# First full version of the GNN message-passing and layer-norm kernel: on-chip edge bucketing, gather and one-hot aggregation, and a pipelined tensor-product update in raw Bass

A Trainium2 kernel in raw Bass, reviewed for correctness before it was run.

## The reference

~~~python
import numpy as np
import jax
import jax.numpy as jnp
def _softmax(x, axis=-1):
    return jax.nn.softmax(x, axis=axis)
def _gelu(x):
    return jax.nn.gelu(x, approximate=True)
def _silu(x):
    return jax.nn.silu(x)
def _sigmoid(x):
    return jax.nn.sigmoid(x)
def _layernorm(x, axis=-1, eps=1e-05):
    m = jnp.mean(x, axis=axis, keepdims=True)
    v = jnp.var(x, axis=axis, keepdims=True)
    return (x - m) / jnp.sqrt(v + eps)
def _scatter_add(tgt, idx, src, axis=0):
    return tgt.at[idx].add(src)
def _segment_sum(src, seg, n):
    return jax.ops.segment_sum(src, seg, n)
kernel_name = 'mk_gnn_resnorm_d1_gnn_r8_cabb2d'
def setup_inputs(seed: int=0):
    np.random.seed(seed)
    _w = jnp.asarray
    def _rec_inputs():
        import jax
        import jax.numpy as jnp
        _gk = jax.random.key(seed)
        x = -0.0005121 + 1.001 * jax.random.normal(jax.random.fold_in(_gk, 1), (6250, 160), jnp.float32)
        _s = jax.random.randint(jax.random.fold_in(_gk, 2), (100000,), 0, 6250, jnp.int32)
        _d = jax.random.randint(jax.random.fold_in(_gk, 3), (100000,), 0, 6250, jnp.int32)
        _loop = jnp.arange(6250, dtype=jnp.int32)
        src = jnp.concatenate([_s, _d, _loop])
        dst = jnp.concatenate([_d, _s, _loop])
        _o = jnp.argsort(dst, stable=True)
        src = src[_o]
        dst = dst[_o]
        edge_attr_4 = 0.000735704 + 1.0001 * jax.random.normal(jax.random.fold_in(_gk, 11), (206250, 4), jnp.float32)
        node_vec1 = -0.00719938 + 0.999885 * jax.random.normal(jax.random.fold_in(_gk, 13), (6250, 1), jnp.float32)
        return (x, src, dst, edge_attr_4, node_vec1)
    x, src, dst, edge_attr_4, node_vec1 = _rec_inputs()
    def _L0_gnn_setup():
        import jax, jax.numpy as jnp
        import numpy as np
        N = 2500
        E = 80000
        INV_SQRT3 = 0.5773502691896258
        INV8 = 0.125
        INV_SQRT32 = 0.17677669529663687
        INV64 = 0.015625
        INV32 = 0.03125
        INV_SQRT2048 = 0.022097086912079608
        key = jax.random.key(seed)
        ks = jax.random.split(key, 16)
        f32 = jnp.float32
        return {'node_features': jax.random.normal(ks[0], (N, 160), f32), 'edge_index': jax.random.randint(ks[1], (2, E), 0, N), 'edge_attr_tensor': jax.random.normal(ks[2], (E, 4), f32), 'node_attr_scalar_raw': jax.random.normal(ks[3], (N, 1), f32), 'Wm_ss': jax.random.normal(ks[4], (64, 64), f32), 'Wm_vv': jax.random.normal(ks[5], (32, 64), f32), 'Wm_sv': jax.random.normal(ks[6], (64, 32), f32), 'Wm_vs': jax.random.normal(ks[7], (32, 32), f32), 'Lm_s': jax.random.normal(ks[8], (64, 64), f32), 'Lm_v': jax.random.normal(ks[9], (32, 32), f32), 'Wu_ss': jax.random.normal(ks[10], (64, 64, 64), f32), 'Wu_vv': jax.random.normal(ks[11], (32, 32, 64), f32), 'Wu_sv': jax.random.normal(ks[12], (64, 32, 32), f32), 'Wu_vs': jax.random.normal(ks[13], (32, 64, 32), f32), 'Lu_s': jax.random.normal(ks[14], (64, 64), f32), 'Lu_v': jax.random.normal(ks[15], (32, 32), f32)}
    _L0_gnn_all = _L0_gnn_setup()
    _L0_gnn_in = {k: v for k, v in _L0_gnn_all.items() if k in ('Wm_ss', 'Wm_vv', 'Wm_sv', 'Wm_vs', 'Lm_s', 'Lm_v', 'Wu_ss', 'Wu_vv', 'Wu_sv', 'Wu_vs', 'Lu_s', 'Lu_v')}
    del _L0_gnn_all
    return {'x': x, 'src': src, 'dst': dst, 'edge_attr_4': edge_attr_4, 'node_vec1': node_vec1, 'L0_gnn_Wm_ss': _L0_gnn_in['Wm_ss'], 'L0_gnn_Wm_vv': _L0_gnn_in['Wm_vv'], 'L0_gnn_Wm_sv': _L0_gnn_in['Wm_sv'], 'L0_gnn_Wm_vs': _L0_gnn_in['Wm_vs'], 'L0_gnn_Lm_s': _L0_gnn_in['Lm_s'], 'L0_gnn_Lm_v': _L0_gnn_in['Lm_v'], 'L0_gnn_Wu_ss': _L0_gnn_in['Wu_ss'], 'L0_gnn_Wu_vv': _L0_gnn_in['Wu_vv'], 'L0_gnn_Wu_sv': _L0_gnn_in['Wu_sv'], 'L0_gnn_Wu_vs': _L0_gnn_in['Wu_vs'], 'L0_gnn_Lu_s': _L0_gnn_in['Lu_s'], 'L0_gnn_Lu_v': _L0_gnn_in['Lu_v']}
def reference(x, src, dst, edge_attr_4, node_vec1, L0_gnn_Wm_ss, L0_gnn_Wm_vv, L0_gnn_Wm_sv, L0_gnn_Wm_vs, L0_gnn_Lm_s, L0_gnn_Lm_v, L0_gnn_Wu_ss, L0_gnn_Wu_vv, L0_gnn_Wu_sv, L0_gnn_Wu_vs, L0_gnn_Lu_s, L0_gnn_Lu_v):
    import jax
    import jax.numpy as jnp
    def _L0_gnn_ref(node_features, edge_index, edge_attr_tensor, node_attr_scalar_raw, Wm_ss, Wm_vv, Wm_sv, Wm_vs, Lm_s, Lm_v, Wu_ss, Wu_vv, Wu_sv, Wu_vs, Lu_s, Lu_v):
        import jax, jax.numpy as jnp
        import numpy as np
        N = 2500
        E = 80000
        INV_SQRT3 = 0.5773502691896258
        INV8 = 0.125
        INV_SQRT32 = 0.17677669529663687
        INV64 = 0.015625
        INV32 = 0.03125
        INV_SQRT2048 = 0.022097086912079608
        n = node_features.shape[0]
        e = edge_attr_tensor.shape[0]
        row, col = (edge_index[0], edge_index[1])
        r_vec = edge_attr_tensor[:, :3]
        dist = edge_attr_tensor[:, 3:4]
        xj = node_features[col]
        s = xj[:, :64]
        v = xj[:, 64:].reshape(e, 32, 3)
        m0 = s @ Wm_ss * dist * INV8 + jnp.einsum('eui,ei->eu', v, r_vec) @ Wm_vv * (INV_SQRT3 * INV_SQRT32)
        m1 = (s @ Wm_sv)[:, :, None] * r_vec[:, None, :] * INV8 + jnp.einsum('eui,uw->ewi', v, Wm_vs) * dist[:, :, None] * INV_SQRT32
        m0 = m0 + s @ Lm_s * INV8
        m1 = m1 + jnp.einsum('eui,uw->ewi', v, Lm_v) * INV_SQRT32
        msg = jnp.concatenate([m0, m1.reshape(e, 96)], axis=-1)
        agg = jax.ops.segment_sum(msg, row, num_segments=n)
        a0 = agg[:, :64]
        a1 = agg[:, 64:].reshape(n, 32, 3)
        xs = node_features[:, :64]
        xv = node_features[:, 64:].reshape(n, 32, 3)
        u0 = jnp.einsum('nu,nv,uvw->nw', xs, a0, Wu_ss) * INV64 + jnp.einsum('nui,nvi,uvw->nw', xv, a1, Wu_vv) * (INV_SQRT3 * INV32)
        u1 = jnp.einsum('nu,nvi,uvw->nwi', xs, a1, Wu_sv) * INV_SQRT2048 + jnp.einsum('nui,nv,uvw->nwi', xv, a0, Wu_vs) * INV_SQRT2048
        u0 = u0 + xs @ Lu_s * INV8
        u1 = u1 + jnp.einsum('nui,uw->nwi', xv, Lu_v) * INV_SQRT32
        upd = jnp.concatenate([u0, u1.reshape(n, 96)], axis=-1)
        return node_features + upd
    edge_index = jnp.stack([src, dst])
    x = _layernorm(x + _L0_gnn_ref(x, edge_index, edge_attr_4, node_vec1, L0_gnn_Wm_ss, L0_gnn_Wm_vv, L0_gnn_Wm_sv, L0_gnn_Wm_vs, L0_gnn_Lm_s, L0_gnn_Lm_v, L0_gnn_Wu_ss, L0_gnn_Wu_vv, L0_gnn_Wu_sv, L0_gnn_Wu_vs, L0_gnn_Lu_s, L0_gnn_Lu_v), axis=-1)
    return x
_drawn_inputs = setup_inputs
def setup_inputs(seed=0):
    import zlib
    import numpy as np
    out = dict(_drawn_inputs(seed))
    spreads = {}
    factors = {}
    for name, (base, spread) in spreads.items():
        noise = np.random.default_rng([zlib.crc32(name.encode()), seed]).standard_normal(out[name].shape)
        drawn = base * np.exp(spread * noise) if base else spread * noise
        out[name] = jnp.asarray(drawn.astype(out[name].dtype))
    for name, factor in factors.items():
        out[name] = (out[name] * factor).astype(out[name].dtype)
    return out
~~~

## The kernel

A first version; none has passed the check yet.

The kernel sorts the 206250 edges into buckets of 128 destination rows. It counts edges per bucket, takes prefix sums on TensorE and scatters six-word records into a padded DRAM table. Each 512-record group then gathers node features, forms edge products and sums them per row by one-hot matmuls, and the group's result is added to its bucket in SBUF. A second pass takes 128-node blocks through message weights, bilinear products, a Gram-matrix term, the residual and layer norm. All five engines run ahead of one another under hand-written semaphores.

~~~python
from contextlib import ExitStack
import concourse.bass as bass
from concourse import mybir
P = 128
LANE = 4
SUPER = P * LANE
SHIFT = SUPER.bit_length() - 1
BITS = P.bit_length() - 1
STEP = 13
CHUNKS = 4
REC = 6
RING = 4
S, V = 64, 32
D = S + 3 * V
SR, VR = 2 * D, 2 * D + 3 * S
SUMS = VR + V
SUMS_A = 2 * D
BANK = 512
ZSS, ZU = S * S // BANK, V * V // BANK
ZALL = ZSS + 2 * ZU
ZRING = 4
RED = ZSS + ZU - 1
REGION = 16592
EPS = 1e-5
INV_SQRT3, INV8, INV_SQRT32 = 0.5773502691896258, 0.125, 0.17677669529663687
INV64, INV32, INV_SQRT2048 = 0.015625, 0.03125, 0.022097086912079608
ALU = mybir.AluOpType
ACT = mybir.ActivationFunctionType
F32, BF16 = mybir.dt.float32, mybir.dt.bfloat16
I32, U32, U16 = mybir.dt.int32, mybir.dt.uint32, mybir.dt.uint16
AX_X = mybir.AxisListType.X
ds = bass.ds
def spread(ap, axis, n):
    ap = ap.unsqueeze(axis)
    shape = list(ap.shape)
    shape[axis] = n
    return ap.to_broadcast(shape)
def gnn_kernel(nc, x, src, dst, attr, node_vec, Wm_ss, Wm_vv, Wm_sv, Wm_vs, Lm_s, Lm_v,
               Wu_ss, Wu_vv, Wu_sv, Wu_vs, Lu_s, Lu_v, out):
    N, E = x.shape[0], src.shape[0]
    NB = -(-N // P)
    NK = NB + 1 + (NB + 1) % 2
    NU = NB + NB % 2
    NX = NU + 1
    NTAIL = N - (NB - 1) * P
    unit = CHUNKS * STEP * (1 if CHUNKS % 2 == 0 else 2)
    COLS = -(-(-(-E // P)) // unit) * unit
    CHUNK = COLS // CHUNKS
    STEPS = COLS // STEP
    CSTEPS = STEPS // CHUNKS
    FULL = E // COLS
    REST = E - FULL * COLS
    assert FULL == P - 1 and 0 < REST < COLS and NX <= NK + 1
    GROUPS = -(-(P * COLS // SUPER + NK) // RING) * RING
    assert GROUPS <= BANK
    SLOTS = GROUPS * SUPER
    table = nc.dram_tensor("edge_table", (SLOTS, REC), F32, kind="Internal").ap()
    groups_of_table = table.rearrange("(q p j) w -> q p (j w)", p=P, j=LANE)
    ctx = ExitStack()
    with ctx:
        def sb(name, shape, dt=F32):
            return ctx.enter_context(nc.sbuf_tensor(name, shape, dt))
        def sem(name):
            return ctx.enter_context(nc.semaphore(name))
        xall = sb("xall", [P, NX, D])
        sums = sb("sums", [P, NK + 1, SUMS])
        ident = sb("ident", [P, P])
        iota = sb("iota", [P, P])
        group_bucket = sb("group_bucket", [P, GROUPS], I32)
        region = sb("region", [P, REGION])
        place = [0]
        def carve(shape, dt=F32):
            n = 1
            for d in shape:
                n *= d
            words = n if dt in (F32, I32, U32) else -(-n // 2)
            v = region[:, place[0]:place[0] + words]
            place[0] += -(-words // 8) * 8
            assert place[0] <= REGION, place[0]
            if dt is not F32:
                v = v.bitcast(dt)[:, 0:n]
            if len(shape) == 2:
                v = v.rearrange("p (a b) -> p a b", b=shape[1])
            if len(shape) == 3:
                v = v.rearrange("p (a b c) -> p a b c", b=shape[1], c=shape[2])
            return v
        row_i = carve([COLS], I32)
        col_i = carve([COLS], I32)
        attr_s = carve([COLS, 4])
        block_b = carve([COLS], BF16)
        slot = carve([COLS])
        ones_row = carve([CHUNK])
        same = [carve([CHUNK], U16) for _ in range(2)]
        scan = [carve([CHUNK]) for _ in range(2)]
        junk = slot.bitcast(BF16)[:, 0:COLS]
        FILL = GROUPS // 4 * LANE // 4
        empty = carve([FILL, REC])
        bucket_no = carve([NK])
        count = carve([NK])
        total_i = carve([NK], I32)
        groups_f = carve([NK])
        first_group = carve([NK])
        before = carve([NK])
        ones_mat = carve([P])
        lower = carve([P])
        first_col = carve([1])
        group_no = carve([GROUPS])
        started = carve([GROUPS])
        stage_rec = [carve([STEP, REC]) for _ in range(2)]
        stage_slot = [carve([STEP], I32) for _ in range(2)]
        place[0] = 0
        rec = [carve([LANE, REC]) for _ in range(RING)]
        xg = [carve([LANE, D]) for _ in range(RING)]
        xd = [carve([LANE, D]) for _ in range(RING)]
        xr = [carve([LANE, 3 * S + V]) for _ in range(RING)]
        hot = [carve([LANE, P]) for _ in range(RING)]
        vprod = [carve([LANE, 3 * V]) for _ in range(RING)]
        place[0] = 0
        w_ss = carve([S * S // 2])
        w_u1 = carve([V * V])
        w_vv = carve([V * V // P, S])
        w_msg = [carve([D]) for _ in range(6)]
        w_lin = [carve([D]) for _ in range(2)]
        blk_sum = carve([SUMS])
        blk_x = [carve([D]) for _ in range(2)]
        flip = [carve([2 * BANK]) for _ in range(2)]
        agg = [carve([D]) for _ in range(2)]
        a0_t = [carve([P]) for _ in range(2)]
        gram = carve([V * V])
        gram_t = [carve([BANK]) for _ in range(2)]
        gtmp = carve([V * V])
        rr = carve([D])
        y1 = carve([D])
        y2 = carve([D])
        stats = carve([6])
        moments = carve([2])
        std = carve([1])
        rstd = carve([1])
        at = place[0]
        prod_ss = [carve([BANK]) for _ in range(2)]
        prod_u = carve([3 * (BANK // V) * 2 * V])
        place[0] = at
        raw_ss = carve([S * S // 2])
        raw_u1 = carve([V * V])
        psum = ctx.enter_context(nc.psum_tensor("psum", [P, 8, BANK], F32))
        s_passed = sem("wait_passed")
        s_pad = sem("edge_pads_cleared")
        s_edges = sem("edges_loaded")
        s_attr = sem("attributes_loaded")
        s_x = sem("x_loaded")
        s_const = sem("constants_ready")
        s_empty = sem("empty_records_ready")
        s_table = sem("table_cleared")
        s_v = sem("vector_chain")
        s_count = sem("edges_counted")
        s_prefix = sem("prefixes_ready")
        s_start = sem("group_starts_ready")
        s_startT = sem("group_starts_turned")
        s_began = sem("started_ready")
        s_gb = sem("group_buckets_summed")
        s_slots = sem("slots_ready")
        s_scan = sem("scan_chain")
        s_staged = sem("records_staged")
        s_scattered = [sem(f"records_scattered{h}") for h in range(2)]
        s_sums0 = sem("sums_cleared")
        s_rec = [sem(f"records_loaded{r}") for r in range(RING)]
        s_xg = [sem(f"x_gathered{r}") for r in range(RING)]
        s_xd = sem("x_times_dist_ready")
        s_vp = sem("v_products_ready")
        s_xr = sem("edge_features_ready")
        s_grp = sem("group_summed")
        s_free = sem("group_buffers_free")
        s_w = sem("weights_cleared")
        s_wload = sem("weights_loaded")
        s_wready = sem("weights_ready")
        s_blk = sem("block_staged")
        s_t = sem("block_turned")
        s_tt = sem("turned_block_copied")
        s_ag = sem("messages_summed")
        s_agc = sem("messages_copied")
        s_a0 = sem("a0_turned")
        s_a0c = sem("a0_turned_copied")
        s_z = sem("product_bank_ready")
        s_zfree = sem("product_banks_free")
        s_red = sem("products_reduced")
        s_g = sem("gram_chain")
        s_gt = sem("gram_turned")
        s_gtc = sem("gram_turned_copied")
        s_u = sem("update_summed")
        s_y = sem("update_chain")
        s_var = sem("variance_ready")
        s_std = sem("deviation_ready")
        s_done = sem("block_done")
        s_store = sem("stored")
        CONSTS = 8
        block = ctx.enter_context(nc.Block())
        def weight_loads():
            for h in range(2):
                yield raw_ss[h * S:h * S + S, :].rearrange("p (v w) -> p v w", v=S), Wu_ss[:, :, h * V:h * V + V]
            yield raw_u1[0:S, :], Wu_sv.rearrange("u v w -> u (v w)")
            yield raw_u1[S:P, :].rearrange("p (u w) -> p u w", w=V), Wu_vs.rearrange("u v w -> v u w")
            yield w_vv, Wu_vv.rearrange("u v w -> (u v) w").rearrange("(c p) w -> p c w", p=P)
            yield w_msg[0][0:S, 0:S], Lm_s
            yield w_msg[2][0:S, 0:S], Wm_ss
            for i in range(2):
                yield w_msg[4][S * i:S * i + S, S + V * i:S + V * i + V], Wm_sv
            yield w_msg[5][0:S, S + 2 * V:D], Wm_sv
            yield w_msg[5][S:S + V, 0:S], Wm_vv
            yield w_lin[0][0:S, 0:S], Lu_s
            for i in range(3):
                c = slice(S + V * i, S + V * i + V)
                yield w_msg[1][i:3 * V:3, c], Lm_v
                yield w_msg[3][i:3 * V:3, c], Wm_vs
                yield w_lin[1][i:3 * V:3, c], Lu_v
        WLOADS = len(list(weight_loads()))
        @block.sync
        def _(sp):
            sp.wait_ge(s_pad, 1)
            for tile_, dram in ((row_i, src), (col_i, dst)):
                sp.dma_start(tile_[0:FULL, :], dram[0:FULL * COLS].rearrange("(p t) -> p t", t=COLS)).then_inc(s_edges, 16)
                sp.dma_start(tile_[FULL:P, 0:REST], dram[FULL * COLS:E].rearrange("(p t) -> p t", p=1)).then_inc(s_edges, 16)
            sp.dma_start(attr_s[0:FULL, :, :], attr[0:FULL * COLS, :].rearrange("(p t) w -> p t w", t=COLS)).then_inc(s_attr, 16)
            sp.dma_start(attr_s[FULL:P, 0:REST, :], attr[FULL * COLS:E, :].rearrange("(p t) w -> p t w", p=1)).then_inc(s_attr, 16)
            sp.wait_ge(s_empty, 3)
            rows = SLOTS // P
            flat = table.rearrange("(p r) w -> p r w", r=rows)
            for c in range(rows // FILL):
                sp.dma_start(flat[:, c * FILL:(c + 1) * FILL, :], empty).then_inc(s_table, 16)
            sp.wait_ge(s_const, CONSTS)
            sp.dma_start(xall[:, 0:NB - 1, :], x[0:(NB - 1) * P, :].rearrange("(b p) d -> p b d", p=P)).then_inc(s_x, 16)
            sp.dma_start(xall[0:NTAIL, NB - 1, :], x[(NB - 1) * P:N, :]).then_inc(s_x, 16)
            for h in range(2):
                sp.wait_ge(s_scattered[h], 16 * STEP * (STEPS // 2))
            with sp.Fori(0, GROUPS // RING) as i:
                for r in range(RING):
                    sp.wait_ge(s_free, i * RING + r + 1)
                    sp.dma_start(rec[r].rearrange("p j w -> p (j w)"),
                                 groups_of_table[ds(i * RING + r, 1)].rearrange("q p f -> (q p) f")).then_inc(s_rec[r], 16)
            sp.wait_ge(s_w, 1)
            with nc.allow_non_contiguous_dma(reason="small weights"):
                for to, frm in weight_loads():
                    sp.dma_start(to, frm).then_inc(s_wload, 16)
            pairs = NU // 2
            with sp.Fori(0, pairs - 1) as i:
                sp.wait_ge(s_done, 2 * i + 2)
                sp.dma_start(out[ds(i * 2 * P, 2 * P), :].rearrange("(b p) d -> p b d", p=P),
                             xall[:, ds(i * 2, 2), :]).then_inc(s_store, 16)
            sp.wait_ge(s_done, NU)
            stores = pairs - 1
            for b in range(NU - 2, NB):
                n = min(P, N - b * P)
                sp.dma_start(out[b * P:b * P + n, :], xall[0:n, b, :]).then_inc(s_store, 16)
                stores += 1
            sp.wait_ge(s_store, 16 * stores)
        @block.gpsimd
        def _(pool):
            g = nc.gpsimd
            g.iota(iota[:, :], [[1, P]], base=0, channel_multiplier=0, allow_small_or_imprecise_dtypes=True).then_inc(s_const, 1)
            g.iota(bucket_no, [[1, NK]], base=0, channel_multiplier=0, allow_small_or_imprecise_dtypes=True).then_inc(s_const, 1)
            g.iota(group_no, [[1, GROUPS]], base=0, channel_multiplier=0, allow_small_or_imprecise_dtypes=True).then_inc(s_const, 1)
            g.memset(ones_mat, 1.0).then_inc(s_const, 1)
            g.memset(ones_row, 1.0).then_inc(s_const, 1)
            pool.wait_ge(s_const, 5)
            g.affine_select(out=lower, in_=ones_mat, pattern=[[1, P]], compare_op=ALU.is_gt, fill=0.0,
                            base=0, channel_multiplier=-1).then_inc(s_const, 1)
            g.affine_select(out=ident[:, :], in_=ones_mat, pattern=[[1, P]], compare_op=ALU.is_equal, fill=0.0,
                            base=0, channel_multiplier=-1).then_inc(s_const, 1)
            g.memset(xall[:, NB - 1:NX, :], 0.0).then_inc(s_const, 1)
            pool.wait_ge(s_table, 16 * (SLOTS // P // FILL))
            with pool.Fori(0, STEPS // 2) as i:
                for h in range(2):
                    pool.wait_ge(s_staged, i * 2 + h + 1)
                    pool.sem_inc(s_passed, 1)
                    for j in range(STEP):
                        g.indirect_dma_start(
                            out=table, out_offset=bass.IndirectOffsetOnAxis(ap=stage_slot[h][:, j:j + 1].bitcast(U32), axis=0),
                            in_=stage_rec[h][:, j, :], in_offset=None).then_inc(s_scattered[h], 16)
            with pool.Fori(0, GROUPS // RING) as i:
                for r in range(RING):
                    pool.wait_ge(s_rec[r], i * 16 + 16)
                    pool.sem_inc(s_passed, 1)
                    for j in range(LANE):
                        g.indirect_dma_start(
                            out=xg[r][:, j, :], out_offset=None, in_=x,
                            in_offset=bass.IndirectOffsetOnAxis(ap=rec[r][:, j, 4:5].bitcast(U32), axis=0)).then_inc(s_xg[r], 16)
            with pool.Fori(0, NU // 2) as i:
                for p in range(2):
                    pool.wait_ge(s_agc, i * 2 + p + 1)
                    pool.wait_ge(s_gt, i * 4 + 2 * p)
                    xv = blk_x[p][:, S:D].rearrange("p (u i) -> p u i", i=3)
                    a1 = agg[p][:, S:D].rearrange("p (i v) -> p i v", i=3)
                    gm, gt = gram.rearrange("p (u v) -> p u v", v=V), gtmp.rearrange("p (u v) -> p u v", v=V)
                    n = i * 10 + p * 5
                    for c in range(3):
                        to = gt if c else gm
                        if c == 2:
                            pool.wait_ge(s_g, n + 3)
                        g.tensor_tensor(to, spread(xv[:, :, c], 2, V), spread(a1[:, c, :], 1, V), ALU.mult).then_inc(s_g, 1)
                        if c:
                            pool.wait_ge(s_g, n + 2 * c)
                            g.tensor_tensor(gm, gm, gt, ALU.add).then_inc(s_g, 1)
        @block.scalar
        def _(act):
            a = nc.scalar
            act.wait_ge(s_attr, 32)
            act.wait_ge(s_edges, 64)
            with act.Fori(0, STEPS // 2) as i:
                for h in range(2):
                    m = i * 2 + h
                    cols = ds(i * 2 * STEP + h * STEP, STEP)
                    act.wait_ge(s_slots, m + 1)
                    act.wait_ge(s_scattered[h], i * 16 * STEP)
                    a.activation(stage_rec[h][:, :, 0:4], attr_s[:, cols, :], ACT.Copy)
                    a.activation(stage_rec[h][:, :, 4].bitcast(I32), col_i[:, cols], ACT.Copy)
                    a.activation(stage_rec[h][:, :, 5], row_i[:, cols], ACT.Copy)
                    a.activation(stage_slot[h], slot[:, cols], ACT.Copy).then_inc(s_staged, 1)
            with act.Fori(0, GROUPS // RING) as i:
                for r in range(RING):
                    act.wait_ge(s_xg[r], i * 16 * LANE + 16 * LANE)
                    for j in range(LANE):
                        last = a.activation(xd[r][:, j, :], xg[r][:, j, :], ACT.Copy, scale=rec[r][:, j, 3:4])
                    last.then_inc(s_xd, 1)
            act.wait_ge(s_wload, 16 * WLOADS)
            a.activation(w_ss.rearrange("p (w v) -> p w v", v=S), raw_ss.rearrange("p (v w) -> p w v", w=V), ACT.Copy, scale=INV64)
            a.activation(w_u1.rearrange("p (w v) -> p w v", v=V), raw_u1.rearrange("p (v w) -> p w v", w=V), ACT.Copy,
                         scale=INV_SQRT2048)
            a.activation(w_vv, w_vv, ACT.Copy, scale=INV_SQRT3 * INV32)
            for k, rows, factor in ((0, slice(0, S), INV8), (1, slice(0, 3 * V), INV_SQRT32), (2, slice(0, S), INV8),
                                    (3, slice(0, 3 * V), INV_SQRT32), (4, slice(0, P), INV8), (5, slice(0, S), INV8),
                                    (5, slice(S, S + V), INV_SQRT3 * INV_SQRT32)):
                a.activation(w_msg[k][rows, :], w_msg[k][rows, :], ACT.Copy, scale=factor)
            a.activation(w_lin[0][0:S, :], w_lin[0][0:S, :], ACT.Copy, scale=INV8)
            a.activation(w_lin[1][0:3 * V, :], w_lin[1][0:3 * V, :], ACT.Copy, scale=INV_SQRT32).then_inc(s_wready, 1)
            act.wait_ge(s_x, 32)
            def ahead(b, p, first=False):
                if not first:
                    act.wait_ge(s_done, b - 1)
                act.wait_ge(s_t, b)
                a.activation(blk_sum, sums[:, ds(b, 1), :].rearrange("p o c -> p (o c)"), ACT.Copy)
                a.activation(blk_x[p], xall[:, ds(b, 1), :].rearrange("p o c -> p (o c)"), ACT.Copy).then_inc(s_blk, 1)
                act.wait_ge(s_t, b + 1)
                a.activation(flip[p][0:S, 0:3 * P], psum[0:S, 4, 0:3 * P], ACT.Copy)
                a.activation(flip[p][S:P, 2 * P:3 * P], psum[0:S, 4, 2 * P:3 * P], ACT.Copy)
                a.activation(flip[p][:, 3 * P:BANK], psum[:, 4, 3 * P:BANK], ACT.Copy)
                a.activation(flip[p][0:3 * V, BANK:2 * BANK], psum[0:3 * V, 5, :], ACT.Copy).then_inc(s_tt, 1)
                act.wait_ge(s_ag, b + 1)
                a.activation(agg[p], psum[:, 6, 0:D], ACT.Copy).then_inc(s_agc, 1)
                act.wait_ge(s_a0, b + 1)
                a.activation(a0_t[p][S:P, :], psum[0:S, 6, 256:256 + P], ACT.Copy).then_inc(s_a0c, 1)
            ahead(0, 0, True)
            with act.Fori(0, NU // 2) as i:
                for p in range(2):
                    b = i * 2 + p
                    ahead(b + 1, 1 - p)
                    for h in range(2):
                        act.wait_ge(s_gt, b * 2 + h + 1)
                        a.activation(gram_t[h], psum[:, 4 + h, :], ACT.Copy).then_inc(s_gtc, 1)
                    act.wait_ge(s_var, b + 1)
                    a.activation(std, moments[:, 1:2], ACT.Sqrt).then_inc(s_std, 1)
        @block.vector
        def _(dve):
            v = nc.vector
            for t, w in ((row_i, NB * P), (col_i, 0)):
                last = v.memset(t[:, REST:COLS], w)
            v.memset(attr_s[:, REST:COLS, :], 0.0).then_inc(s_pad, 1)
            v.memset(empty, 0.0).then_inc(s_empty, 1)
            dve.wait_ge(s_empty, 1)
            v.memset(empty[:, :, 5], -1.0).then_inc(s_empty, 2)
            dve.wait_ge(s_edges, 64)
            v.tensor_scalar(slot.bitcast(I32), row_i, BITS, None, ALU.arith_shift_right).then_inc(s_v, 1)
            dve.wait_ge(s_v, 1)
            v.tensor_copy(block_b, slot.bitcast(I32)).then_inc(s_v, 1)
            v.tensor_scalar(row_i, row_i, P - 1, None, ALU.bitwise_and).then_inc(s_v, 1)
            dve.wait_ge(s_v, 3)
            dve.wait_ge(s_const, CONSTS)
            with dve.Fori(0, NK) as k:
                dve.wait_ge(s_count, k)
                v.tensor_scalar(junk, block_b, bucket_no[:, ds(k, 1)], 0.0, ALU.is_equal, ALU.add,
                                accum_out=count[:, ds(k, 1)]).then_inc(s_count, 1)
            dve.wait_ge(s_prefix, 1)
            v.tensor_copy(total_i, psum[:, 0, 0:NK]).then_inc(s_v, 1)
            dve.wait_ge(s_v, 4)
            v.tensor_scalar(total_i, total_i, SUPER - 1, None, ALU.add).then_inc(s_v, 1)
            dve.wait_ge(s_v, 5)
            v.tensor_scalar(total_i, total_i, SHIFT, None, ALU.arith_shift_right).then_inc(s_v, 1)
            dve.wait_ge(s_v, 6)
            v.tensor_copy(groups_f, total_i).then_inc(s_v, 1)
            dve.wait_ge(s_v, 7)
            v.tensor_tensor_scan(first_group, ones_mat[:, 0:NK], groups_f, 0.0, ALU.mult, ALU.add).then_inc(s_v, 1)
            dve.wait_ge(s_v, 8)
            v.tensor_tensor(first_group, first_group, groups_f, ALU.subtract).then_inc(s_start, 1)
            dve.wait_ge(s_start, 1)
            v.tensor_scalar(before, psum[:, 0, NK:2 * NK], -1.0, None, ALU.add).then_inc(s_v, 1)
            dve.wait_ge(s_v, 9)
            v.scalar_tensor_tensor(out=before, in0=first_group, scalar=float(SUPER), in1=before,
                                   op0=ALU.mult, op1=ALU.add).then_inc(s_v, 1)
            dve.wait_ge(s_startT, 1)
            v.tensor_copy(first_col[0:NK, :], psum[0:NK, 1, 0:1]).then_inc(s_v, 1)
            dve.wait_ge(s_v, 11)
            v.tensor_scalar(started[0:NK, :], group_no[0:NK, :], first_col[0:NK, 0:1], None, ALU.is_ge).then_inc(s_began, 1)
            dve.wait_ge(s_gb, 1)
            v.tensor_scalar(group_bucket[:, :], psum[:, 2, 0:GROUPS], -1.0, None, ALU.add).then_inc(s_v, 1)
            for c in range(CHUNKS):
                cols = slice(c * CHUNK, (c + 1) * CHUNK)
                with dve.Fori(0, NK // 2) as k:
                    n = k * 8 + c * 4 * NK
                    dve.wait_ge(s_scan, n)
                    for h in range(2):
                        v.tensor_scalar(same[h], block_b[:, cols], bucket_no[:, ds(k * 2 + h, 1)], None, ALU.is_equal).then_inc(s_scan, 1)
                    for h in range(2):
                        dve.wait_ge(s_scan, n + 1 + h)
                        v.tensor_tensor_scan(scan[h], ones_row, same[h], before[:, ds(k * 2 + h, 1)], ALU.mult, ALU.add).then_inc(s_scan, 1)
                    for h in range(2):
                        dve.wait_ge(s_scan, n + 3 + 3 * h)
                        dve.sem_inc(s_passed, 1)
                        v.tensor_copy(before[:, ds(k * 2 + h, 1)], scan[h][:, CHUNK - 1:CHUNK]).then_inc(s_scan, 1)
                        v.copy_predicated(slot[:, cols], same[h], scan[h]).then_inc(s_scan, 1)
                dve.wait_ge(s_scan, (c + 1) * 4 * NK)
                v.engine_nop().then_inc(s_slots, CSTEPS)
            v.memset(sums[:, :, :], 0.0).then_inc(s_sums0, 1)
            dve.wait_ge(s_sums0, 1)
            v.engine_nop().then_inc(s_free, RING)
            def features(i, r):
                dve.wait_ge(s_xg[r], i * 16 * LANE + 16 * LANE)
                s_part = xg[r][:, :, 0:S]
                v_part = xg[r][:, :, S:D].rearrange("p j (u i) -> p j u i", i=3)
                v.tensor_tensor(vprod[r].rearrange("p j (u i) -> p j u i", i=3), v_part,
                                spread(rec[r][:, :, 0:3], 2, V), ALU.mult).then_inc(s_vp, 1)
                v.tensor_tensor(xr[r][:, :, 0:3 * S].rearrange("p j (i u) -> p j i u", u=S), spread(s_part, 2, 3),
                                spread(rec[r][:, :, 0:3], 3, S), ALU.mult)
                v.tensor_tensor(hot[r], spread(iota[:, :], 1, LANE), spread(rec[r][:, :, 5], 2, P), ALU.is_equal)
                dve.wait_ge(s_vp, i * RING + r + 1)
                v.tensor_reduce(xr[r][:, :, 3 * S:3 * S + V], vprod[r].rearrange("p j (u i) -> p j u i", i=3), AX_X,
                                ALU.add).then_inc(s_xr, 1)
            def add_group(q, r):
                bucket = dve.value_load(group_bucket[0:1, ds(q, 1)], min_val=0, max_val=NK - 1)
                dve.wait_ge(s_grp, q + 1)
                dve.wait_ge(s_free, q + RING)
                to = sums[:, ds(bucket, 1), :].rearrange("p o c -> p (o c)")
                bank = 2 * (r % 2)
                v.tensor_tensor(to[:, 0:SUMS_A], to[:, 0:SUMS_A], psum[:, bank, 0:SUMS_A], ALU.add)
                v.tensor_tensor(to[:, SUMS_A:SUMS], to[:, SUMS_A:SUMS], psum[:, bank + 1, 0:SUMS - SUMS_A], ALU.add).then_inc(s_free, 1)
            for r in range(RING):
                features(0, r)
                if r:
                    add_group(r - 1, r - 1)
            with dve.Fori(1, GROUPS // RING) as i:
                for r in range(RING):
                    features(i, r)
                    add_group(i * RING + r - 1, (r - 1) % RING)
            add_group(GROUPS - 1, RING - 1)
            dve.wait_ge(s_free, GROUPS + RING)
            for t in w_msg + w_lin:
                last = v.memset(t, 0.0)
            last.then_inc(s_w, 1)
            v.engine_nop().then_inc(s_zfree, ZRING)
            dve.wait_ge(s_wready, 1)
            def update(i, p):
                b = i * 2 + p
                a0 = agg[p][:, 0:S]
                a1 = agg[p][:, S:D].rearrange("p (i v) -> p i v", i=3)
                xv = blk_x[p][:, S:D].rearrange("p (u i) -> p i u", i=3)
                pu = prod_u.rearrange("p (i w k) -> p i w k", i=3, k=2 * V)
                rr0, rr1 = rr[:, 0:S], rr[:, S:D]
                W0, W1 = BANK // S, BANK // V
                dve.wait_ge(s_agc, b + 1)
                def reduce_ss(z):
                    dve.wait_ge(s_zfree, b * ZALL + ZRING + z + 1)
                    w = z // 2 * W0 + z % 2 * V
                    v.tensor_reduce(rr0[:, w:w + W0], prod_ss[z % 2].rearrange("p (w k) -> p w k", k=S), AX_X,
                                    ALU.add).then_inc(s_red, 1)
                for z in range(ZSS):
                    if z >= 2:
                        dve.wait_ge(s_red, b * RED + z - 1)
                    dve.wait_ge(s_z, b * ZALL + z + 1)
                    v.tensor_tensor(prod_ss[z % 2].rearrange("p (w k) -> p w k", k=S),
                                    psum[:, z % ZRING, :].rearrange("p (w k) -> p w k", k=S), spread(a0, 1, W0),
                                    ALU.mult).then_inc(s_zfree, 1)
                    if z:
                        reduce_ss(z - 1)
                for c in range(ZU):
                    for k, other in enumerate((a1, xv)):
                        z = ZSS + 2 * c + k
                        if k == 0 and c:
                            dve.wait_ge(s_red, b * RED + ZSS + c)
                        dve.wait_ge(s_z, b * ZALL + z + 1)
                        for m in range(3):
                            last = v.tensor_tensor(pu[:, m, :, k * V:(k + 1) * V],
                                                   psum[:, z % ZRING, :].rearrange("p (w k) -> p w k", k=V),
                                                   spread(other[:, m], 1, W1), ALU.mult)
                        last.then_inc(s_zfree, 1)
                        if z == ZSS:
                            reduce_ss(ZSS - 1)
                    dve.wait_ge(s_zfree, b * ZALL + ZRING + z + 1)
                    last = v.tensor_reduce(rr1.rearrange("p (i w) -> p i w", w=V)[:, :, c * W1:(c + 1) * W1], pu, AX_X,
                                           ALU.add)
                    last.then_inc(s_red if c < ZU - 1 else s_y, 1)
                dve.wait_ge(s_u, b + 1)
                v.tensor_scalar(y1, blk_x[p], 2.0, None, ALU.mult)
                dve.wait_ge(s_y, b * 6 + 1)
                v.tensor_tensor(y2, psum[:, 7, 0:D], rr, ALU.add).then_inc(s_y, 1)
                dve.wait_ge(s_y, b * 6 + 2)
                v.tensor_tensor(y1[:, 0:S], y1[:, 0:S], y2[:, 0:S], ALU.add)
                y1v = y1[:, S:D].rearrange("p (w i) -> p i w", i=3)
                v.tensor_tensor(y1v, y1v, y2[:, S:D].rearrange("p (i w) -> p i w", i=3), ALU.add).then_inc(s_y, 1)
                dve.wait_ge(s_y, b * 6 + 3)
                v.bn_stats(stats, y1).then_inc(s_y, 1)
                dve.wait_ge(s_y, b * 6 + 4)
                dve.sem_inc(s_passed, 1)
                v.bn_aggr(moments, stats).then_inc(s_y, 1)
                dve.wait_ge(s_y, b * 6 + 5)
                v.tensor_scalar(moments[:, 1:2], moments[:, 1:2], EPS, None, ALU.add).then_inc(s_var, 1)
                dve.wait_ge(s_std, b + 1)
                v.reciprocal(rstd, std).then_inc(s_y, 1)
                dve.wait_ge(s_y, b * 6 + 6)
                v.tensor_scalar(xall[:, ds(b, 1), :].rearrange("p o c -> p (o c)"), y1, moments[:, 0:1], rstd, ALU.subtract,
                                ALU.mult).then_inc(s_done, 1)
            with dve.Fori(0, NU // 2) as i:
                for p in range(2):
                    update(i, p)
        @block.tensor
        def _(pe):
            t = nc.tensor
            pe.wait_ge(s_const, CONSTS)
            pe.wait_ge(s_count, NK)
            t.matmul(psum[:, 0, 0:NK], ones_mat, count, start=True, stop=True)
            t.matmul(psum[:, 0, NK:2 * NK], lower, count, start=True, stop=True).then_inc(s_prefix, 1)
            pe.wait_ge(s_start, 1)
            t.transpose(psum[0:NK, 1, 0:P], first_group, ident[:, :]).then_inc(s_startT, 1)
            pe.wait_ge(s_began, 1)
            t.matmul(psum[:, 2, 0:GROUPS], ones_mat[0:NK, :], started[0:NK, :], start=True, stop=True).then_inc(s_gb, 1)
            with pe.Fori(0, GROUPS // RING) as i:
                for r in range(RING):
                    q = i * RING + r
                    bank = 2 * (r % 2)
                    pe.wait_ge(s_xr, q + 1)
                    pe.wait_ge(s_xd, q + 1)
                    pe.wait_ge(s_free, q + RING - 1)
                    for j in range(LANE):
                        first, end = j == 0, j == LANE - 1
                        t.matmul(psum[:, bank, 0:D], hot[r][:, j, :], xg[r][:, j, :], start=first, stop=end, skip_group_check=True)
                        t.matmul(psum[:, bank, D:2 * D], hot[r][:, j, :], xd[r][:, j, :], start=False, stop=end, skip_group_check=True)
                        last = t.matmul(psum[:, bank + 1, 0:SUMS - SUMS_A], hot[r][:, j, :], xr[r][:, j, :], start=first, stop=end,
                                        skip_group_check=True)
                    last.then_inc(s_grp, 1)
            pe.wait_ge(s_wready, 1)
            turned = [(P, 2 * D, 3 * P), (S, 0, 0), (S, D, P), (3 * V, S, 4 * P), (3 * V, D + S, 5 * P),
                      (3 * V, 2 * D + 2 * S, 6 * P)]
            weight_of = [4, 0, 2, 1, 3, 5]
            def turn(b, p):
                pe.wait_ge(s_blk, b + 1)
                for rows, c, to in turned:
                    t.transpose(psum[0:rows, 4 + to // BANK, to % BANK:to % BANK + P], blk_sum[:, c:c + rows], ident[:, :])
                t.transpose(psum[0:S, 4, 2 * P:3 * P], blk_x[p][:, 0:S], ident[:, :])
                t.transpose(psum[0:3 * V, 5, 3 * P:4 * P], blk_x[p][:, S:D], ident[:, :]).then_inc(s_t, 1)
            def messages(b, p):
                pe.wait_ge(s_tt, b + 1)
                for n, (rows, c, to) in enumerate(turned):
                    last = t.matmul(psum[:, 6, 0:D], flip[p][0:rows, to:to + P], w_msg[weight_of[n]][0:rows, :],
                                    start=(n == 0), stop=(n == len(turned) - 1))
                last.then_inc(s_ag, 1)
            def turn_a0(b, p):
                pe.wait_ge(s_const, CONSTS)
                pe.wait_ge(s_agc, b + 1)
                t.transpose(psum[0:S, 6, 256:256 + P], agg[p][:, 0:S], ident[:, :]).then_inc(s_a0, 1)
            def products(b, p, z0, z1):
                for z in range(z0, z1):
                    pe.wait_ge(s_zfree, b * ZALL + z + 1)
                    if z < ZSS:
                        half = slice(z % 2 * S, z % 2 * S + S)
                        lhs, rhs = flip[p][half, 2 * P:3 * P], w_ss[half, z // 2 * BANK:(z // 2 + 1) * BANK]
                    else:
                        c, k = (z - ZSS) // 2, (z - ZSS) % 2
                        rhs = w_u1[k * S:k * S + S, c * BANK:(c + 1) * BANK]
                        lhs = a0_t[p][S:P, :] if k else flip[p][0:S, 2 * P:3 * P]
                    t.matmul(psum[:, z % ZRING, :], lhs, rhs, start=True, stop=True).then_inc(s_z, 1)
            turn(0, 0)
            messages(0, 0)
            turn_a0(0, 0)
            with pe.Fori(0, NU // 2) as i:
                for p in range(2):
                    b = i * 2 + p
                    products(b, p, 0, 5)
                    pe.wait_ge(s_gtc, b * 2)
                    turn(b + 1, 1 - p)
                    products(b, p, 5, 8)
                    pe.wait_ge(s_a0c, b + 1)
                    messages(b + 1, 1 - p)
                    products(b, p, 8, 10)
                    turn_a0(b + 1, 1 - p)
                    products(b, p, 10, ZALL)
                    pe.wait_ge(s_g, b * 5 + 5)
                    for c in range(8):
                        last = t.transpose(psum[:, 4 + c // 4, c % 4 * P:c % 4 * P + P], gram[:, c * P:(c + 1) * P], ident[:, :])
                        if c % 4 == 3:
                            last.then_inc(s_gt, 1)
                    pe.wait_ge(s_done, b)
                    t.matmul(psum[:, 7, 0:D], flip[p][0:S, 2 * P:3 * P], w_lin[0][0:S, :], start=True, stop=False, skip_group_check=True)
                    t.matmul(psum[:, 7, 0:D], flip[p][0:3 * V, 7 * P:8 * P], w_lin[1][0:3 * V, :], start=False, stop=False,
                             skip_group_check=True)
                    for c in range(8):
                        if c % 4 == 0:
                            pe.wait_ge(s_gtc, b * 2 + c // 4 + 1)
                        last = t.matmul(psum[:, 7, 0:S], gram_t[c // 4][:, c % 4 * P:c % 4 * P + P], w_vv[:, c, :],
                                        start=False, stop=(c == 7), skip_group_check=True)
                    last.then_inc(s_u, 1)
_INS = ['x', 'src', 'dst', 'edge_attr_4', 'node_vec1', 'L0_gnn_Wm_ss', 'L0_gnn_Wm_vv', 'L0_gnn_Wm_sv', 'L0_gnn_Wm_vs',
        'L0_gnn_Lm_s', 'L0_gnn_Lm_v', 'L0_gnn_Wu_ss', 'L0_gnn_Wu_vv', 'L0_gnn_Wu_sv', 'L0_gnn_Wu_vs', 'L0_gnn_Lu_s',
        'L0_gnn_Lu_v']
def kernel(**inputs):
    import numpy as _np
    import concourse.bacc as _bacc
    from concourse import mybir as _mybir
    from concourse.bass_utils import run_bass_kernel_spmd as _run
    nc = _bacc.Bacc("TRN2", target_bir_lowering=False, num_devices=1)
    arrays, args = {}, []
    for name in _INS:
        a = _np.ascontiguousarray(inputs[name])
        arrays[f"in_{name}_dram"] = a
        args.append(nc.dram_tensor(f"in_{name}_dram", a.shape, _mybir.dt.from_np(a.dtype), kind="ExternalInput").ap())
    out = nc.dram_tensor("out_0_dram", inputs['x'].shape, _mybir.dt.float32, kind="ExternalOutput").ap()
    gnn_kernel(nc, *args, out)
    r = _run(nc, [arrays], core_ids=[0])
    return r.results[0]["out_0_dram"]
~~~

## The check

The check is the build for the chip, then a run in the instruction-level simulator with its race detector on. The run must end, and the outputs must be finite and agree with the reference within bounds. The ways it can end:

A. it passes
B. a data race: two accesses to the same memory (SBUF, PSUM or DRAM) that nothing orders, a PSUM bank conflict among them
C. a semaphore race: a wait that different increments can meet, or an increment or clear that is not ordered with a wait and can change what the wait sees
D. deadlock or hang: instructions wait on each other for ever, whether the build finds the cycle, the simulator stops, or the run times out
E. NaN or inf turns up in an output or on the way
F. wrong values: finite, but they differ from the reference by more than the check allows
G. a read of memory that was never written or still holds another tile's data, or an access out of bounds
H. the build refuses the kernel: no space, an operand or instruction that the hardware rules do not allow, or a check of the builder such as low-precision accumulation
I. the chip stops the program with an error

## The review, before the run

Sizes: NB=49, NK=50, NU=50, NX=51, COLS=1612, CHUNK=403, STEPS=124, REST=1526, GROUPS=456, FILL=114. At most 403+50=453 groups are used, so 456 suffice.

**Space.** xall 32640, sums 110976, ident and iota 1024, group_bucket 1824 and region 66368 bytes make 212832. The Trainium skill's SBUF page gives about 208 KiB usable, which is 212992. It fits, very tightly. The three carve passes peak at 16136, 12384 and 16032 words, below 16592.

**Bucketing.** Most dependent Vector steps here wait on `s_v`, whose counts 1 to 11 match. One scan-loop trip adds 8 to `s_scan`, and 25 trips give 200 = `4 * NK`. Waits n+1, n+2, n+3 and n+6 name the right producers. Pad edges get row 6272, hence bucket 49, which is never stored. Empty slots carry row -1 and column 0, so `hot` is zero and the gather stays in bounds. `junk` aliases `slot`, but every slot element is rewritten by exactly one bucket.

**Staging and scatter.** `s_scattered[h]` reaches 16·13·62=12896, as SP expects. ACT's wait `i * 16 * STEP` covers exactly the DMAs issued so far, so no later DMA can fill the count. Slots are unique, so the scatters in flight write disjoint rows. This needs a detector that resolves indirect addresses.

**Group ring.** `s_free` starts at 4. SP's wait of q+1 means groups through q-4 are added, which frees rec, xg, xd, xr and hot. PE's wait `q + RING - 1` means q-2 is added, which frees the bank pair. The add waits on `q + RING`, so repeated buckets are ordered. The total of 460 matches `GROUPS + RING`.

At j=0 the start on columns 0:160 clears the whole bank's bits, as the skill's PSUM page says. The `start=False` matmul on 160:320 therefore overwrites first and accumulates later.

`value_load` reads `group_bucket` from the sequencer. The scan loop's waits, each followed by `dve.sem_inc(s_passed, 1)`, come after that write, so it is ordered.

**Reused region.** `s_w` follows all adds, and the weight DMAs wait on it. `prod_ss` and `prod_u` overlay the raw weights, but Vector waits for `s_wready`.

**Block pipeline.** Per block the counts are `s_zfree` 12, `s_red` 9, `s_y` 6, `s_g` 5, and `s_gt` and `s_gtc` 2 each. All waits agree.
- Banks 0–3: `s_zfree` holds product n until n-4 has been read.
- Banks 4–5: `turn` waits `s_gtc` at b*2, and the gram transposes come after `s_tt`.
- Bank 6: `turn_a0` waits `s_agc`, and the next `messages` waits `s_a0c`.
- Bank 7: PE waits `s_done` at b.
- `ahead(b+1)` waits `s_done` at b, so blk_x, agg, flip and a0_t of that parity are free. `blk_sum` is guarded by `s_t`.
- The extra `ahead(50)` reads sums[50] and xall[50], both cleared.

No wait cycle appears: PE's turn of b+1 needs only block b-1 done.

**Values.** Rows `i:3*V:3` match the (u i) layout after transposition, and the outputs are (i w). `weight_of` matches `turned`. All scale factors agree with the reference. The result is 2x+upd, and zero rows stay finite through EPS. Flip partitions 96–127 of the second half are unwritten but never read.

**Stores.** 24 pair stores plus the 106-row tail make 25 increments, as waited.

**Least trust.** Most doubt rests on operand rules that the code alone does not settle. These are the partition-strided weight DMAs `w_msg[1][i:3*V:3, c]`, the register-addressed pointer scalars and `accum_out` such as `count[:, ds(k, 1)]`, the uint16 mask in `copy_predicated`, and the very tight SBUF budget. The overlapping indirect scatters come next. None shows a definite fault.

Chances: A 57%, B 11%, C 4%, D 4%, E 1%, F 6%, G 4%, H 12%, I 1%.
Forecast: A

## The result

The version passed the check.

## Why

The version passed. No earlier try and no run with a part left out is shown, so the reasons below come from the code. Every slip described is not run.

**Group banks.** Groups alternate between banks 0–1 and 2–3. `s_free` starts at 4 and each add raises it by 1. PE's `pe.wait_ge(s_free, q + RING - 1)` therefore means that groups through q-2, the last user of the same pair, have been added. In VectorE's program order that add also comes before the `tensor_reduce` whose `s_xr` PE waits for, so a smaller value here would not by itself let PE in early if VectorE finishes its instructions in order.

**Two sums in one bank.** In the shared bank only the matmul on columns 0:160 uses `start=first`; the one on `D:2 * D` has `start=False`. The third matmul also uses `start=first`, but it writes the other bank of the pair. As the Trainium skill's page "PSUM — Partial Sum Buffer" states, a start clears the written bits of the whole bank. At j=0 the second range therefore overwrites, and it accumulates afterwards. Giving it `start=first` as well would clear the first range's bits, and j=1 would then overwrite that range's j=0 part.

**Ring buffers.** SP loads `rec[r]` for group q only after `sp.wait_ge(s_free, i * RING + r + 1)`, which means that group q-4 has been added. That add waited on `s_grp`, so PE was finished with `hot`, `xg`, `xd` and `xr` of the slot.

**Padding.** 1612 − 1526 = 86 pad edges take row `NB * P` = 6272, which is bucket 49 and is never stored. Zero attributes alone would not suffice: the `Lm_s` and `Lm_v` messages use no attribute. With row 0, node 0 would gain 86 extra messages.

**Scatter staging.** ACT reuses a half after `act.wait_ge(s_scattered[h], i * 16 * STEP)`. That equals all increments issued on that semaphore so far, so no later DMA can supply part of it.

**Block pipeline.**
- In banks 4–5, `pe.wait_ge(s_gtc, b * 2)` protects the previous Gram copies. `messages` waits on `s_tt` before the next Gram transposes are issued.
- In bank 6, `pe.wait_ge(s_a0c, b + 1)` keeps the next messages off a bank that ACT still reads.
- In `ahead`, `act.wait_ge(s_done, b - 1)` means that the earlier block of the same parity is finished. ACT's wait on `s_var` at the end of its preceding trip already comes after the residual step's read of `blk_x[p]`, so the code does not show that this wait is needed for that buffer.
- Per block `s_zfree` rises by 12 and `s_red` by 9, and the waits use `ZALL` and `RED`. The 12 products are three full turns of the four banks.

**Increments that stand for several instructions.** `hot` and most of `xr` carry no increment of their own. PE relies on the `s_xr` of the `tensor_reduce` issued after them. `stage_rec` relies on the increment of `stage_slot`, and the first three `xd` writes rely on the last one. These hold if each engine finishes its instructions in order.

**Space.** The named tensors need 212832 bytes per partition, and the build accepted them.

**What the evidence does not settle.** A pass does not show which waits are necessary. Nor does it show how the detector treats the data-dependent rows of the scatters, or what the increments of `s_passed`, on which nothing waits, contribute.

## On a chip

A simulator pass leaves open whether increments such as the one on `s_xr` cover the unsignalled writes before them on silicon; the code relies on this, and the skill's PSUM page says only that the ScalarE and VectorE queues are strict FIFO and that an engine's semaphore update fires on that instruction's completion. The skill's ScalarE page gives sqrt a loose table budget and advises measuring. No chip run is shown.

## The review in hindsight

The forecast was right. What decided it was turning each wait into a named earlier group or block, above all "PE's wait `q + RING - 1` means q-2 is added, which frees the bank pair", and checking the totals per block.

One sentence is inaccurate: "The scan loop's waits, each followed by `dve.sem_inc(s_passed, 1)`, come after that write". Only the wait `n + 3 + 3 * h` is followed by it; the waits on `n` and on `n + 1 + h` are not. The write to `group_bucket` makes the twelfth increment of `s_v`, and no wait names that value. Its order before `value_load` comes from later waits on work of the same engine. The conclusion stood, but the argument was looser than it read.

The review also did not discuss the increments that cover several earlier instructions, such as `s_xr` for `hot`, `xr` and the reduction. That was worth a line, because counting increments against waits does not expose it.

The operand forms and the SBUF budget that it marked as least trusted were all accepted by the build.

## What to carry to other kernels

In a hand-synchronised ring, turn every wait value into "which trip is finished now" and compare that with the last user of the same slot or bank; an initial credit such as `s_free` = 4 must enter that sum.
When two accumulations are open at once in the same bank and quadrants of PSUM, check that they use disjoint columns and that only the first matmul issued there carries the start flag, because the flag clears the whole bank's written bits on the quadrants it writes.
List the outputs that have no increment of their own, and name the later instruction whose increment covers them.
Send padding to a place that is never stored when some terms do not depend on the zeroed attribute.
